# A change to a kernel

A Trainium2 kernel in raw Bass. Each change is traced through the code before it is run; then its result is given, and at the end why.

## The inputs

From the reference program:

~~~python
kernel_name = 'mk_decoder_preln_d1_seqx_r2_1687d3'
~~~

The reference program's inputs, by name, type and shape:

~~~text
x: float32 [16, 100, 512]
ctx_768: float32 [16, 722, 384]
L0_attn_Wq: float32 [512, 512]
L0_attn_bq: float32 [512]
L0_attn_Wk: float32 [512, 512]
L0_attn_bk: float32 [512]
L0_attn_Wv: float32 [512, 512]
L0_attn_bv: float32 [512]
L0_attn_Wo: float32 [512, 512]
L0_attn_bo: float32 [512]
L0_xattn_q_w: float32 [512, 512]
L0_xattn_q_b: float32 [512]
L0_xattn_kv_w: float32 [384, 1024]
L0_xattn_kv_b: float32 [1024]
L0_xattn_proj_w: float32 [512, 512]
L0_xattn_proj_b: float32 [512]
L0_ffn_gate_w: float32 [8, 512]
L0_ffn_gate_b: float32 [8]
L0_ffn_expert_w: float32 [8, 512, 512]
L0_ffn_expert_b: float32 [8, 512]
~~~

## The kernel

This version passes the check below. Parts that the changes do not touch are left out, as marked.

~~~python
from contextlib import ExitStack
import concourse.bass as bass
import numpy as np
from concourse import mybir
F32 = mybir.dt.float32
F16 = mybir.dt.float16
ALU = mybir.AluOpType
ACT = mybir.ActivationFunctionType
AXIS = mybir.AxisListType
P = 128
B, L, D = 16, 100, 512
LC, DC = 722, 384
H, DH = 16, 32
E = 8
T = B * L
# ... lines 16 to 25 stand in the diff
PSCALE = 1.0 / (WSCALE * WSCALE)
SOFT = PSCALE / float(np.sqrt(DH))
# ... lines 28 to 50 stand in the diff
EXP_STEPS = (5, 6)
SUM_STEPS = (6, 7)
EARLY = 11
EXTRA_CHUNKS = {
    B - 1: {0: ["FG0", "FW0"], 1: ["FW1"], 2: ["FW2", "FW3"], **{t + 3: [f"FX{t}"] for t in range(EARLY)},
            15: ["FL0"]},
# ... lines 57 to 64 stand in the diff
class Iteration:
    def __init__(self, n, odd, cross=True, prep=True, tail=True):
        self.n, self.odd, self.cross, self.prep, self.tail = n, odd, cross, prep, tail
# ... lines 68 to 79 left out
        prep = head
# ... lines 81 to 94 left out
        before = self.done(chunk) - 4
        return None if isinstance(before, int) and before <= 0 else before
    def done(self, chunk):
        return self._before(0) + self.order.index(chunk) + 1
# ... lines 99 to 102 left out
def build_layer(nc, x, ctx, sWq, sbq, sWk, sbk, sWv, sbv, sWo, sbo, cWq, cbq, cWkv, cbkv, cWp, cbp,
                gW, gb, eW, eb, rope, x2_dram, out):
    with ExitStack() as stack:
        def sb(name, shape, dt=F32):
            return stack.enter_context(nc.sbuf_tensor(name, shape, dt))
        def sem(name):
            return stack.enter_context(nc.semaphore(name))
# ... lines 110 to 112 left out
        w_kv = sb("w_kv", [P, KC, 2, 2 * D], F16)
        ident = sb("ident", [P, P])
# ... lines 115 to 121 stand in the diff
        x_in = sb("x_in", [L, D])
        x_norm = sb("x_norm", [L, D])
        x_mid = [sb(f"x_mid{i}", [L, D]) for i in range(2)]
# ... lines 125 to 129 left out
        tmp_q, tmp_k = sb("tmp_q", [P, KD, L]), sb("tmp_k", [P, KD, L])
        split_qk = sb("split_qk", [P, 4, KD, L], F16)
        stack_q = [sb(f"stack_q{i}", [3 * DH, H, L], F16) for i in range(2)]
        sv = sb("sv", [L, H, 2, DH], F16)
        c_raw = sb("c_raw", [CW, CT, DC])
        c_flat = c_raw[:].rearrange("p t c -> p (t c)")
        s_sc = c_flat[0:L, 0:H * L].rearrange("q (g c) -> q g c", g=4)
# ... lines 137 to 149 stand in the diff
        arena = sb("arena", [P, 2, H, LC], F16)
        stack_k = [arena[0:3 * DH, i] for i in range(2)]
# ... lines 152 to 158 stand in the diff
        raw_loaded = [sem(f"raw_loaded{i}") for i in range(5)]
        kv_loaded, p_loaded = sem("kv_loaded"), sem("p_loaded")
        wT_ready, wT_high, wT_low = sem("wT_ready"), sem("wT_high"), sem("wT_low")
        w_high, w_low = sem("w_high"), sem("w_low")
        x_loaded, ctx_loaded = sem("x_loaded"), sem("ctx_loaded")
        chunk_ready, chunk_high, chunk_out = sem("chunk_ready"), sem("chunk_high"), sem("chunk_out")
# ... lines 165 to 167 left out
        qk_rotated, qk_high, qk_split = (sem(n) for n in ("qk_rotated", "qk_high", "qk_split"))
        cq_high, cq_split = sem("cq_high"), sem("cq_split")
        s_max_done, s_shifted, s_exp, s_sum_done, s_rinv_done, s_scaled = (
            sem(n) for n in ("s_max_done", "s_shifted", "s_exp", "s_sum_done", "s_rinv_done", "s_scaled"))
        cq_stacked = [sem(f"cq_stacked{c}") for c in range(HT)]
# ... lines 173 to 184 stand in the diff
            if not isinstance(value, int):
                engine.sem_inc(wait_over, 1)
        def split3(pe, out_ap, pairs):
            last = None
            for i, (a, b) in enumerate(pairs):
                for j, (pa, pb) in enumerate(((0, 0), (0, 1), (1, 0))):
                    last = pe.matmul(out_ap, a(pa), b(pb), start=(i == 0 and j == 0),
                                     stop=(i == len(pairs) - 1 and j == 2))
            return last
# ... lines 194 to 209 left out
        g_raw, g_T, g_bias = x_in[0:E], sb("g_T", [P, 2, KD, E], F16), sb("g_bias", [P, E])
# ... lines 211 to 216 left out
        e_bias = c_flat[0:E, TT * P:TT * P + D]
        y_zeroed, g_loaded = sem("y_zeroed"), sem("g_loaded")
# ... lines 219 to 222 left out
        tokT_ready, tokT_out, eb_ready, eb_out = (sem(n) for n in ("tokT_ready", "tokT_out", "eb_ready", "eb_out"))
        e_T, e_high, e_low = sem("e_T"), sem("e_high"), sem("e_low")
        g_now_set, y_ready, y_done, y_stored = (sem(n) for n in ("g_now_set", "y_ready", "y_done", "y_stored"))
# ... lines 226 to 232 stand in the diff
            with engine.Fori(0, (E - 4) // 2) as i:
# ... lines 234 to 237 left out
        def load_expert(sp, e, odd):
            sp.dma_start(raw_e[odd], eW[e].rearrange("(o p) h -> p o h", p=P)).then_inc(e_loaded[odd], 16)
        def load_y(sp, t):
            n = min(P, T - t * P)
            sp.wait_ge(x2_stored, 16 * ((t * P + n - 1) // L + 1))
            if t == TT - 1:
                sp.wait_ge(y_zeroed, 1)
            sp.dma_start(y[0:n, t], x2_dram.rearrange("b l d -> (b l) d")[t * P:t * P + n]).then_inc(y_loaded[t], 16)
# ... lines 246 to 403 left out
        def ffn_norm(pool, it, t):
            pool.wait_ge(f_stats, t + 1)
            pool.tensor_scalar(nmean3[:, t:t + 1], moments3[:, t, 0:1], -1.0, None, ALU.mult).then_inc(f_half, 1)
            pool.tensor_scalar(rstd3[:, t:t + 1], moments3[:, t, 1:2], EPS, None, ALU.add).then_inc(f_half, 1)
            pool.wait_ge(f_half, 2 * t + 2)
            pool.tensor_tensor(rstd3[:, t:t + 1], rstd3[:, t:t + 1], half[:], ALU.pow).then_inc(f_rstd, 1)
            pool.wait_ge(f_rstd, t + 1)
            if t >= 2:
                before = it if f"FX{t - 2}" in it.order else Iteration(B - 1, True, prep=False)
                pool.wait_ge(chunk_out, before.done(f"FX{t - 2}"))
            pool.tensor_scalar(y_norm[t % 2], y[:, t], nmean3[:, t:t + 1], rstd3[:, t:t + 1], ALU.add, ALU.mult)\
                .then_inc(f_norm, 1)
# ... lines 416 to 426 left out
        def load_x(sp, m):
            sp.dma_start(x_in[:], x[m]).then_inc(x_loaded, 16)
        def load_ctx(sp, m):
# ... lines 430 to 468 stand in the diff
                sp.wait_ge(chunk_out, it.done("OP"))
                load_expert(sp, 0, 0)
                sp.dma_start(g_raw, gW).then_inc(g_loaded, 16)
                for t in range(EARLY - 1):
                    load_y(sp, t)
                sp.wait_ge(g_loaded, 16)
                sp.dma_start(e_bias, eb).then_inc(g_loaded, 16)
        @block.sync
        def _(sp):
            raw = flat32[:, 0:5 * KD * D].rearrange("p (w k f) -> p w k f", w=5, k=KD)
            load_x(sp, 0)
            sp.dma_start(raw[:, 0], sWq.rearrange("(k p) f -> p k f", p=P)).then_inc(raw_loaded[0], 16)
            sp.dma_start(rope_t[:], rope).then_inc(const_loaded, 16)
            for i, b in enumerate((sbq, sbk, cbq, cbkv[0:D], sbv, cbkv[D:2 * D])):
                sp.dma_start(b_rows[KD * i:KD * (i + 1)], b.rearrange("(m p) -> m p", p=P)).then_inc(const_loaded, 16)
            for dst, b in ((b_so, sbo), (b_cp, cbp)):
# ... lines 485 to 491 stand in the diff
            sp.dma_start(raw_kv, cWkv.rearrange("(k p) f -> p k f", p=P)).then_inc(kv_loaded, 16)
# ... lines 493 to 497 left out
        def pe_chunk(pe, it, name):
# ... lines 499 to 560 left out
            elif name in ("OP", "TP"):
                pe.wait_ge(chunk_out, it.done("SO" if name == "OP" else "TT"))
                w = w_self["o"] if name == "OP" else w_cross["p"]
                last = split3(pe, f[0:L, 0:D], [(lambda p, k=k: oT[:, p, k], lambda p, k=k: w[:, k, p])
                                                for k in range(KD)])
            elif kind == "CX":
# ... lines 567 to 574 stand in the diff
                pe.wait_ge(chunk_out, it.done("CX5"))
                o, hf = i // 2, i % 2
                last = split3(pe, f[:, 0:HC],
                              [(lambda p, k=k: w_kv[:, k, p, o * P:(o + 1) * P],
                                lambda p, k=k: cT[:, k, p, hf * HC:(hf + 1) * HC]) for k in range(KC)])
            elif kind == "FG":
                pe.wait_ge(g_loaded, 16)
                for k in range(KD):
                    last = pe.transpose(f[:, k * E:(k + 1) * E], g_raw[:, k * P:(k + 1) * P], ident[0:E, 0:E])
            elif kind == "FW":
                pe.wait_ge(e_loaded[0], 16)
# ... lines 586 to 596 left out
            elif kind == "CV":
# ... lines 598 to 605 stand in the diff
            g = H * n + h
            if not (isinstance(g, int) and g < 1):
                pe.wait_ge(exp_done, g)
            if h < HT:
                pe.wait_ge(k_stacked[h], 16 * 3 * (n + 1))
                pe.wait_ge(cq_stacked[h], 16 * 3 * (n + 1))
            for hf in range(2):
                last = pe.matmul(score[0:L, hf, 0:HC], stack_q[odd][:, h],
# ... lines 614 to 637 stand in the diff
            for h in range(H):
                if isinstance(n, int) and n == B and h == H - 1:
                    pe.wait_ge(chunk_out, it.all_before())
                    for t in range(AHEAD):
# ... lines 642 to 659 stand in the diff
        @block.tensor
        def _(pe):
# ... lines 662 to 665 left out
            for i in range(4 * KD):
# ... lines 667 to 672 left out
                for o in range(KD):
# ... lines 674 to 680 stand in the diff
            if name not in SPLIT:
# ... lines 682 to 690 left out
            elif kind == "SP":
                if i % 2 == 0:
# ... lines 693 to 699 stand in the diff
                        act.wait_ge(k_stacked[c], 16 * 3 * (it.n + 1))
                op = act.activation(split_k[:, 0, i // 2, (i % 2) * HC:(i % 2 + 1) * HC], f[:, 0:HC],
# ... lines 702 to 704 left out
            elif kind == "FW":
                op = act.activation(wT_e[0][:, i, 0], f[:, 0:D], ACT.Copy, scale=WSCALE)
# ... lines 707 to 723 stand in the diff
            for h in range(H):
                if isinstance(n, int) and n < 0 and 1 <= h < 4:
                    w, src, loaded = cross_weights[h - 1]
                    act.wait_ge(loaded, 16)
                    act.activation(w[:, :, 0], src, ACT.Copy, scale=WSCALE).then_inc(w_high, 1)
                if isinstance(n, int) and n == B and h == ROUTE_STEP:
# ... lines 730 to 740 stand in the diff
                        for name in it.steps[h][int(what):][:1]:
# ... lines 742 to 748 left out
        def _(act):
            raw = flat32[:, 0:5 * KD * D].rearrange("p (w k f) -> p w k f", w=5, k=KD)
            for i in range(4 * KD):
                act.wait_ge(wT_ready, i + 1)
# ... lines 753 to 758 stand in the diff
            w, src, _ = cross_weights[i]
            dve.wait_ge(w_high, i + 1)
            dve.scalar_tensor_tensor(w[:, :, 1], src, WSCALE, w[:, :, 0], ALU.mult, ALU.subtract).then_inc(w_low, 1)
        def dve_chunk(dve, it, name):
# ... lines 763 to 770 left out
            def low(dst, src, high):
                return dve.tensor_tensor(dst, src, high, ALU.subtract)
# ... lines 773 to 778 left out
                op = dve.tensor_tensor((tmp_q if name == "SQ" else tmp_k)[:],
                                       f[:, 0:KD * L].rearrange("p (k l) -> p k l", k=KD),
                                       b_part[:, int(name == "SK")].unsqueeze(2).to_broadcast([P, KD, L]), ALU.add)
# ... lines 782 to 803 left out
            elif name == "TP":
                buf = x_mid[not it.odd]
# ... lines 806 to 813 stand in the diff
                                              split_k[:, 0, i // 2, c], ALU.add, ALU.subtract)
# ... lines 815 to 823 left out
            elif kind == "FL":
                t = slice(0, EARLY) if i == 0 else slice(EARLY, TT)
                op = dve.scalar_tensor_tensor(gates[:, t], f[:, t.start * E:t.stop * E]
                                              .rearrange("p (t e) -> p t e", e=E), 1.0 / WSCALE,
# ... lines 828 to 834 stand in the diff
            dve.wait_ge(score_ready, g + 1)
            if not (isinstance(g, int) and g < 2 * H):
                dve.wait_ge(exp_done, g - H)
            dve.tensor_reduce(c_max[:, int(odd), h:h + 1], score[0:L, :, 0:HC], AXIS.XY, ALU.max)\
               .then_inc(max_done, 1)
# ... lines 840 to 849 stand in the diff
                dve.wait_ge(c_out_done, n)
# ... lines 851 to 860 stand in the diff
            dve.bn_stats(stats[0:L], src).then_inc(bn_done, 1)
            wait_alone(dve, bn_done, count + 1)
# ... lines 863 to 870 left out
        def dve_iteration(dve, it):
            n, m = it.n, it.n + 1
            begun = not (isinstance(n, int) and n <= 0)
            for h in range(H):
# ... lines 875 to 880 left out
                elif isinstance(n, int) and n == B and h == H - 1:
                    for t in range(EARLY, TT):
                        ffn_stats(dve, t)
# ... lines 884 to 923 stand in the diff
                i = int(name[2])
                dve.wait_ge(chunk_out, it.done(name))
# ... lines 926 to 931 left out
        def _(dve):
# ... lines 933 to 944 stand in the diff
            dve.tensor_scalar(b_part[:].rearrange("p b k -> p (b k)"), psum[:, 7, 0:6 * KD], WSCALE, None, ALU.mult)\
# ... lines 946 to 952 left out
            for i in range(4 * KD):
                dve.wait_ge(wT_high, i + 1)
                w = w_self["qkvo"[i // KD]]
                dve.scalar_tensor_tensor(w[:, i % KD, 1], psum[:, i % 8], WSCALE, w[:, i % KD, 0],
# ... lines 957 to 963 stand in the diff
            pool.wait_ge(ln_shift, 2 * count + 2)
            pool.tensor_tensor(rstd[0:L], shift[0:L, 1:2], half[0:L], ALU.pow).then_inc(ln_rstd, 1)
# ... lines 966 to 973 stand in the diff
        def pool_split_q(pool, count):
# ... lines 975 to 1034 stand in the diff
        "L0_xattn_proj_w", "L0_xattn_proj_b", "L0_ffn_gate_w", "L0_ffn_gate_b", "L0_ffn_expert_w",
# ... lines 1036 to 1057 left out
~~~

## The check

Each version is built for the chip and then run in the instruction-level simulator with its race detector on. The run must end, and the outputs must be finite and agree with the reference within bounds. A version can fail by a data race, a semaphore race, a deadlock, NaN or inf, wrong values, a read of memory that it has not written, or a refusal by the build. The simulator fills memory that was never written with NaN and refuses most reads of bytes that still belong to an earlier tile.

## Change 1, to the kernel above

~~~diff
--- before.py
+++ after.py
@@ -16,10 +16,13 @@
 KD, KC = D // P, DC // P
 HT = P // DH
 CT = 6
-CW = 121
-LCP = CT * CW
+CW = 128
+CLAST = LC - (CT - 1) * CW
 HC = LC // 2
-HP = LCP // 2
+HP = CT * CW // 2
+PR = 112
+PT = 2 * CT * PR
+LAG = 3
 TT = (T + P - 1) // P
 TLAST = T - (TT - 1) * P
 WSCALE = 32.0
@@ -28,23 +31,22 @@
 EPS = 1e-5
 MASKED = -1e30
 BANK = 512
-OCOL = 304
 KLOW, KHIGH, QLOW, QHIGH = range(4)
 STEP_CHUNKS = [
     ["X1T", "CX0", "SQ"],
-    ["CX1", "SK"],
-    ["CX2", "CX3", "SV"],
-    ["CX4", "CX5", "TT"],
-    ["SS0", "SS1", "TP"],
-    ["SS2", "SS3", "CK0"],
-    ["CV0", "CK1"],
-    ["SP0", "SP1", "CK2"],
-    ["SP2", "SP3", "CK3"],
-    ["CK4", "SO"],
-    ["CK5", "OP"],
-    ["CK6", "CK7"],
-    ["X2T", "CV1", "CQ"],
-    ["CV2", "CV3"],
+    ["CX1", "SK", "CX2"],
+    ["CX3", "SV"],
+    ["CX4", "CX5", "CK0"],
+    ["CK1", "SS0", "SS1", "CK2"],
+    ["TT", "CK3", "SS2", "SS3"],
+    ["TP"],
+    ["CV0", "CK4"],
+    ["SP0", "SP1", "CV1"],
+    ["SP2", "SP3", "CK5"],
+    ["SO", "CK6"],
+    ["OP"],
+    ["CK7", "CV2"],
+    ["X2T", "CV3", "CQ"],
     ["CV4"],
     ["CV5"],
 ]
@@ -57,8 +59,8 @@
     -1: {3: ["BV0", "BV1"]},
     B: {15: [f"FX{t}" for t in range(EARLY, TT)] + ["FL1"]},
 }
-PE_ORDER = "0SOT123"
-ACT_ORDER = "0PE123"
+PE_ORDER = "0SO123"
+ACT_ORDER = "0E1H23"
 DVE_ORDER = "M0L123"
 SPLIT = ("X1T", "SV", "SP0", "SP1", "SP2", "SP3", "SO", "X2T", "TT") + tuple(
     [f"CX{c}" for c in range(6)] + ["FG0"] + [f"FW{k}" for k in range(KD)] + [f"FX{t}" for t in range(TT)] + [f"CK{c}" for c in range(8)] + [f"CV{c}" for c in range(6)])
@@ -115,7 +117,6 @@
         mask = sb("mask", [L, L])
         rope_t = sb("rope_t", [P, L])
         b_part = sb("b_part", [P, 6, KD])
-        b_rows = sb("b_rows", [6 * KD, P])
         b_value = sb("b_value", [P, 2, 2, KD], F16)
         b_so, b_cp = sb("b_so", [L, D]), sb("b_cp", [L, D])
         half = sb("half", [P, 1])
@@ -137,13 +138,15 @@
         s_scT = s_sc.bitcast(F16)
         s_max, s_sum, s_rinv = sb("s_max", [L, H]), sb("s_sum", [L, H]), sb("s_rinv", [L, H])
         oT = xT
-        cT = sb("cT", [P, KC, 2, LCP], F16)
+        cT = sb("cT", [P, KC, 2, LC], F16)
         split_k = sb("split_k", [P, 2, KD, LC], F16)
         cv_all = [sb(f"cv{i}", [P, CT * H * 2 * DH], F16) for i in range(2)]
-        cv = [c[0:CW].rearrange("k (t h p d) -> k t h p d", t=CT, h=H, p=2) for c in cv_all]
-        prob = [sb(f"prob{i}", [L, LCP]) for i in range(2)]
-        probT_all = sb("probT", [CW, 2 * CT * L + P - L], F16)
-        probT = probT_all[:, 0:2 * CT * L].rearrange("k (p c) -> k p c", p=2)
+        cv = [c[:].rearrange("k (t h p d) -> k t h p d", t=CT, h=H, p=2) for c in cv_all]
+        prob = [sb(f"prob{i}", [L, LC]) for i in range(2)]
+        b_rows = prob[0][0:6 * KD, 0:P]
+        prob16 = sb("prob16", [PR, 2, 2, CT * CW], F16)
+        probT_all = sb("probT", [P, 2, PT + P - L - (PR - L)], F16)
+        probT = [probT_all[:, i, 0:PT].rearrange("k (t q) -> k t q", q=PR) for i in range(2)]
         c_max, c_bias, c_sum = (sb(n, [L, 2, H]) for n in ("c_max", "c_bias", "c_sum"))
         c_rinv = sb("c_rinv", [L, H])
         c_out = sb("c_out", [L, D])
@@ -152,7 +155,7 @@
         flat32 = arena[:].rearrange("p a h c -> p (a h c)").bitcast(F32)
         psum = stack.enter_context(nc.psum_tensor("psum", [P, 8, BANK], F32))
         score = psum[:, 0:2]
-        pT = psum[:, 4:6]
+        head_out = psum[:, 4:6, 0:4 * 2 * DH]
         filler = [psum[:, b] for b in (6, 7, 2, 3)]
         const_loaded, setup_done, ident_done = sem("const_loaded"), sem("setup_done"), sem("ident_done")
         bias_ready_T, bias_done = sem("bias_ready_T"), sem("bias_done")
@@ -173,12 +176,13 @@
         k_stacked = [sem(f"k_stacked{c}") for c in range(HT)]
         score_ready, max_done, bias_ready, exp_done = (
             sem(n) for n in ("score_ready", "max_done", "bias_ready", "exp_done"))
-        pT_ready, pT_high, pT_low, pT_out, head_done = (
-            sem(n) for n in ("pT_ready", "pT_high", "pT_low", "pT_out", "head_done"))
-        c_rinv_done, c_summed, c_out_done = sem("c_rinv_done"), sem("c_summed"), sem("c_out_done")
+        prob_high, prob_low, head_done, heads_summed = (
+            sem(n) for n in ("prob_high", "prob_low", "head_done", "heads_summed"))
+        prob_turned = [sem(f"prob_turned{i}") for i in range(2)]
+        c_rinv_done, c_out_done = sem("c_rinv_done"), sem("c_out_done")
         bv_high, bv_split = sem("bv_high"), sem("bv_split")
         x2_stored = sem("x2_stored")
-        probT_padded = sem("probT_padded")
+        prob_padded = sem("prob_padded")
         wait_over = sem("wait_over")
         def wait_alone(engine, semaphore, value):
             engine.wait_ge(semaphore, value)
@@ -226,7 +230,7 @@
         rank_set = sem("rank_set")
         last_it = Iteration(B, False, cross=False, prep=False)
         ALL_CHUNKS = last_it.all_before() + len(last_it.order)
-        ROUTE_STEP = 5
+        ROUTE_STEP = 7
         ROUTED = 20
         def experts(engine, body):
             body(0, 0, 0, True)
@@ -430,39 +434,61 @@
             full = CT - 1
             sp.dma_start(c_raw[:, 0:full], ctx[m, 0:full * CW].rearrange("(t p) c -> p t c", p=CW))\
               .then_inc(ctx_loaded, 16)
-            sp.dma_start(c_raw[0:LC - full * CW, full], ctx[m, full * CW:LC]).then_inc(ctx_loaded, 16)
+            sp.dma_start(c_raw[0:CLAST, full], ctx[m, full * CW:LC]).then_inc(ctx_loaded, 16)
+        def stack_keys(sp, odd_m, c):
+            for r, part in enumerate((0, 0, 1)):
+                sp.dma_start(stack_k[odd_m][DH * r:DH * (r + 1), c::HT],
+                             split_k[DH * c:DH * (c + 1), part]).then_inc(k_stacked[c], 16)
+        def stack_queries(sp, odd_m, c):
+            for r, slot in enumerate((QHIGH, QLOW, QHIGH)):
+                sp.dma_start(stack_q[odd_m][DH * r:DH * (r + 1), c::HT],
+                             split_qk[DH * c:DH * (c + 1), slot]).then_inc(cq_stacked[c], 16)
+        def turn_probs(sp, n, h):
+            g = H * n + h
+            if not (isinstance(g, int) and g < 2):
+                wait_alone(sp, head_done, g - 1)
+            wait_alone(sp, prob_low, g + 1)
+            sp.dma_start_transpose(out=probT[h % 2], in_=prob16[:, h % 2].rearrange("q p k -> q (p k)"))\
+              .then_inc(prob_turned[h % 2], 16)
         def sync_iteration(sp, it):
             n, m = it.n, it.n + 1
-            if it.tail:
-                wait_alone(sp, chunk_out, it.done("TP"))
-                sp.dma_start(x2_dram[n - 1], x_mid[1 if not it.odd else 0][:]).then_inc(x2_stored, 16)
-                if isinstance(n, int) and n == B - 1:
-                    sp.wait_ge(head_done, H * n)
-                    load_expert(sp, 1, 1)
-                    load_y(sp, EARLY - 1)
-                elif isinstance(n, int) and n == B:
-                    for t in range(EARLY, TT):
-                        load_y(sp, t)
-            if it.prep and not (isinstance(n, int) and n == B - 2):
-                wait_alone(sp, chunk_out, it.done("SO"))
-                load_ctx(sp, n + 2)
-            if it.prep:
-                odd_m = not it.odd
-                if not (isinstance(n, int) and n == B - 2):
-                    wait_alone(sp, chunk_out, it.done("OP"))
-                    load_x(sp, n + 2)
-                if it.tail:
-                    wait_alone(sp, score_ready, H * n)
-                wait_alone(sp, chunk_out, it.done(f"CK{2 * KD - 1}"))
-                for c in range(HT):
-                    for r, part in enumerate((0, 0, 1)):
-                        sp.dma_start(stack_k[odd_m][DH * r:DH * (r + 1), c::HT],
-                                     split_k[DH * c:DH * (c + 1), part]).then_inc(k_stacked[c], 16)
-                wait_alone(sp, cq_split, m + 1)
-                for c in range(HT):
-                    for r, slot in enumerate((QHIGH, QLOW, QHIGH)):
-                        sp.dma_start(stack_q[odd_m][DH * r:DH * (r + 1), c::HT],
-                                     split_qk[DH * c:DH * (c + 1), slot]).then_inc(cq_stacked[c], 16)
+            odd_m = not it.odd
+            for h in range(H):
+                if h == 0 and it.cross:
+                    wait_alone(sp, cq_split, m)
+                    for c in range(2, HT):
+                        stack_queries(sp, it.odd, c)
+                if h == 7 and it.tail:
+                    wait_alone(sp, chunk_out, it.done("TP"))
+                    sp.dma_start(x2_dram[n - 1], x_mid[1 if not it.odd else 0][:]).then_inc(x2_stored, 16)
+                    if isinstance(n, int) and n == B - 1:
+                        sp.wait_ge(head_done, H * n)
+                        load_expert(sp, 1, 1)
+                        load_y(sp, EARLY - 1)
+                    elif isinstance(n, int) and n == B:
+                        for t in range(EARLY, TT):
+                            load_y(sp, t)
+                if it.prep and not (isinstance(n, int) and n == B - 2):
+                    if h == 11:
+                        wait_alone(sp, chunk_out, it.done("SO"))
+                        load_ctx(sp, n + 2)
+                    if h == 12:
+                        wait_alone(sp, chunk_out, it.done("OP"))
+                        load_x(sp, n + 2)
+                if it.prep:
+                    if h == 13:
+                        if it.tail:
+                            wait_alone(sp, score_ready, H * n)
+                        wait_alone(sp, chunk_out, it.done(f"CK{2 * KD - 1}"))
+                    if h in (13, 14):
+                        for c in range(2 * (h - 13), 2 * (h - 12)):
+                            stack_keys(sp, odd_m, c)
+                    if h == 15:
+                        wait_alone(sp, cq_split, m + 1)
+                        for c in range(2):
+                            stack_queries(sp, odd_m, c)
+                if it.cross:
+                    turn_probs(sp, n, h)
             if isinstance(n, int) and n == B - 2:
                 for c in range(HT):
                     sp.wait_ge(k_stacked[c], 16 * 3 * B)
@@ -485,7 +511,6 @@
                 sp.dma_start(dst[:], b.partition_broadcast(L)).then_inc(const_loaded, 16)
             sp.dma_start(g_bias[:], gb.partition_broadcast(P)).then_inc(const_loaded, 16)
             sp.dma_start(raw[:, 1], sWk.rearrange("(k p) f -> p k f", p=P)).then_inc(raw_loaded[1], 16)
-            sp.wait_ge(setup_done, 2)
             load_ctx(sp, 0)
             for i, w in ((2, sWv), (3, sWo)):
                 sp.dma_start(raw[:, i], w.rearrange("(k p) f -> p k f", p=P)).then_inc(raw_loaded[i], 16)
@@ -567,8 +592,9 @@
                 pe.wait_ge(ctx_loaded, 16 * 2 * (m + 1))
                 k, hf = i // 2, i % 2
                 for j in range(3):
-                    last = pe.transpose(f[:, j * CW:(j + 1) * CW], c_raw[:, 3 * hf + j, k * P:(k + 1) * P],
-                                        ident[0:CW, 0:CW])
+                    r = CLAST if 3 * hf + j == CT - 1 else CW
+                    last = pe.transpose(f[:, j * CW:j * CW + r], c_raw[0:r, 3 * hf + j, k * P:(k + 1) * P],
+                                        ident[0:r, 0:r])
             elif kind == "CK":
                 if isinstance(it.n, int) and it.n < 0:
                     pe.wait_ge(w_low, 1)
@@ -598,8 +624,9 @@
                 if isinstance(it.n, int) and it.n < 0:
                     pe.wait_ge(w_low, 1)
                 pe.wait_ge(chunk_out, it.done("CX5"))
-                last = split3(pe, f[0:CW, 0:D],
-                              [(lambda p, k=k: cT[:, k, p, i * CW:(i + 1) * CW],
+                r = CLAST if i == CT - 1 else CW
+                last = split3(pe, f[0:r, 0:D],
+                              [(lambda p, k=k: cT[:, k, p, i * CW:i * CW + r],
                                 lambda p, k=k: w_kv[:, k, p, D:2 * D]) for k in range(KC)])
             last.then_inc(chunk_ready, 1)
         def pe_scores(pe, n, odd, h):
@@ -614,24 +641,19 @@
                                  stack_k[odd][:, h, hf * HC:(hf + 1) * HC], start=True, stop=True)
             last.then_inc(score_ready, 1)
         def pe_head_out(pe, n, odd, h):
-            pe.wait_ge(pT_out, H * n + h + 1)
-            o = OCOL + 2 * DH * (h % 2)
+            g, group = H * n + h, 4 * n + h // 4
+            if h % 4 == 0 and not (isinstance(group, int) and group < 2):
+                pe.wait_ge(heads_summed, group - 1)
+            pe.wait_ge(prob_turned[h % 2], 16 * (H // 2 * n + h // 2 + 1))
+            o = 2 * DH * (h % 4)
             for t in range(CT):
+                r = CLAST if t == CT - 1 else CW
                 for p in range(2):
-                    c = (p * CT + t) * L
-                    last = pe.matmul(pT[:, h % 4 // 2, o:o + 2 * DH], probT_all[:, c:c + P],
-                                     cv[odd][:, t, h].rearrange("k p d -> k (p d)"),
+                    c = (p * CT + t) * PR
+                    last = pe.matmul(head_out[:, h // 4 % 2, o:o + 2 * DH], probT_all[0:r, h % 2, c:c + P],
+                                     cv[odd][0:r, t, h].rearrange("k p d -> k (p d)"),
                                      start=t + p == 0, stop=t + p == CT)
             last.then_inc(head_done, 1)
-        def pe_transpose_probs(pe, n, h):
-            g = H * n + h
-            pe.wait_ge(exp_done, g + 1)
-            if not (isinstance(g, int) and g < 1):
-                pe.wait_ge(pT_out, g)
-            for t in range(CT):
-                last = pe.transpose(pT[0:CW, t // 3, (t % 3) * L:(t % 3 + 1) * L],
-                                    prob[h % 2][:, t * CW:(t + 1) * CW], ident[0:L, 0:L])
-            last.then_inc(pT_ready, 1)
         def pe_iteration(pe, it):
             n = it.n
             begun = not (isinstance(n, int) and n <= 0)
@@ -642,18 +664,13 @@
                         pe_tile(pe, 0, 0, t)
                 for what in PE_ORDER:
                     if what == "S":
-                        if it.cross and h + 1 < H:
-                            pe_scores(pe, n, it.odd, h + 1)
-                        elif h + 1 == H and it.prep:
-                            pe_scores(pe, n + 1, not it.odd, 0)
+                        if it.cross:
+                            pe_scores(pe, n, it.odd, h)
                     elif what == "O":
-                        if h == 0 and begun:
-                            pe_head_out(pe, n - 1, not it.odd, H - 1)
-                        elif h > 0 and it.cross:
-                            pe_head_out(pe, n, it.odd, h - 1)
-                    elif what == "T":
-                        if it.cross:
-                            pe_transpose_probs(pe, n, h)
+                        if h < LAG and begun:
+                            pe_head_out(pe, n - 1, not it.odd, H + h - LAG)
+                        elif h >= LAG and it.cross:
+                            pe_head_out(pe, n, it.odd, h - LAG)
                     else:
                         for name in it.steps[h][int(what):][:1]:
                             pe_chunk(pe, it, name)
@@ -674,7 +691,7 @@
                     last = pe.transpose(psum[:, i % 8, o * P:(o + 1) * P], raw[:, w, o, k * P:(k + 1) * P], ident[:])
                 last.then_inc(wT_ready, 1)
             pe.wait_ge(wT_low, 4 * KD)
-            pe.wait_ge(probT_padded, 1)
+            pe.wait_ge(prob_padded, 2)
             pipeline(pe, lambda it: pe_iteration(pe, it))
             ffn_tensor(pe)
         def act_chunk(act, it, name):
@@ -693,7 +710,8 @@
                     act.wait_ge(s_sum_done, 2 * (it.n + 1) + i // 2 + 1)
                 op = act.activation(s_scT[:, i, 0:4 * L], f[0:L, 0:4 * L], ACT.Copy)
             elif kind == "CX":
-                op = act.activation(cT[:, i // 2, 0, (i % 2) * HP:(i % 2 + 1) * HP], f[:, 0:HP], ACT.Copy)
+                w = HP if i % 2 == 0 else LC - HP
+                op = act.activation(cT[:, i // 2, 0, (i % 2) * HP:(i % 2) * HP + w], f[:, 0:w], ACT.Copy)
             elif kind == "CK":
                 if i == 0 and not (isinstance(it.n, int) and it.n < 0):
                     for c in range(HT):
@@ -707,17 +725,23 @@
             elif kind == "FX":
                 op = act.activation(xT3[i][:, 0].rearrange("p k t -> p (k t)"), f[:, 0:KD * P], ACT.Copy)
             elif kind == "CV":
-                op = act.activation(cv[not it.odd][:, i, :, 0], f[0:CW, 0:D].rearrange("k (h d) -> k h d", h=H), ACT.Copy)
+                r = CLAST if i == CT - 1 else CW
+                op = act.activation(cv[not it.odd][0:r, i, :, 0], f[0:r, 0:D].rearrange("k (h d) -> k h d", h=H), ACT.Copy)
             op.then_inc(chunk_high, 1)
         def act_exp(act, n, odd, h):
-            act.wait_ge(bias_ready, H * n + h + 1)
-            act.activation(prob[h % 2][:, 0:LC].rearrange("q (a k) -> q a k", a=2), score[0:L, :, 0:HC],
+            g = H * n + h
+            if not (isinstance(g, int) and g < 2):
+                act.wait_ge(prob_low, g - 1)
+            act.wait_ge(bias_ready, g + 1)
+            act.activation(prob[h % 2][:].rearrange("q (a k) -> q a k", a=2), score[0:L, :, 0:HC],
                            ACT.Exp, bias=c_bias[:, int(odd), h:h + 1], scale=SOFT,
                            accum_out=c_sum[:, int(odd), h:h + 1]).then_inc(exp_done, 1)
         def act_probs_high(act, n, h):
-            act.wait_ge(pT_ready, H * n + h + 1)
-            act.activation(probT[:, 0].rearrange("k (a c) -> k a c", a=2), pT[0:CW, :, 0:3 * L], ACT.Copy)\
-               .then_inc(pT_high, 1)
+            g = H * n + h
+            if not (isinstance(g, int) and g < 2):
+                act.wait_ge(prob_turned[h % 2], 16 * (H // 2 * n + h // 2))
+            act.wait_ge(exp_done, g + 1)
+            act.activation(prob16[0:L, h % 2, 0, 0:LC], prob[h % 2][:], ACT.Copy).then_inc(prob_high, 1)
         cross_weights = ((w_kv, raw_kv, kv_loaded), (w_cross["q"], raw_q, raw_loaded[4]), (w_cross["p"], raw_p, p_loaded))
         def act_iteration(act, it):
             n = it.n
@@ -730,11 +754,9 @@
                     act_route(act, 0)
                 for what in ACT_ORDER:
                     if what == "E":
-                        if it.cross and h + 1 < H:
-                            act_exp(act, n, it.odd, h + 1)
-                        elif h + 1 == H and it.prep:
-                            act_exp(act, n + 1, not it.odd, 0)
-                    elif what == "P":
+                        if it.cross:
+                            act_exp(act, n, it.odd, h)
+                    elif what == "H":
                         if it.cross:
                             act_probs_high(act, n, h)
                     else:
@@ -753,6 +775,7 @@
                 act.activation(w_self["qkvo"[i // KD]][:, i % KD, 0], psum[:, i % 8], ACT.Copy, scale=WSCALE)\
                    .then_inc(wT_high, 1)
             act.wait_ge(bias_done, 1)
+            act.wait_ge(prob_padded, 2)
             pipeline(act, lambda it: act_iteration(act, it))
             ffn_scalar(act)
         def dve_cross_weights(dve, i):
@@ -806,8 +829,9 @@
                 dve.wait_ge(x_biased, 2 * n)
                 op = dve.scalar_tensor_tensor(buf[:], f[0:L, 0:D], PSCALE, buf[:], ALU.mult, ALU.add)
             elif kind == "CX":
-                c = slice((i % 2) * HP, (i % 2 + 1) * HP)
-                op = low(cT[:, i // 2, 1, c], f[:, 0:HP], cT[:, i // 2, 0, c])
+                w = HP if i % 2 == 0 else LC - HP
+                c = slice((i % 2) * HP, (i % 2) * HP + w)
+                op = low(cT[:, i // 2, 1, c], f[:, 0:w], cT[:, i // 2, 0, c])
             elif kind == "CK":
                 c = slice((i % 2) * HC, (i % 2 + 1) * HC)
                 op = dve.scalar_tensor_tensor(split_k[:, 1, i // 2, c], f[:, 0:HC], b_part[:, 3, i // 2:i // 2 + 1],
@@ -828,7 +852,8 @@
                                               g_bias[:].unsqueeze(1).to_broadcast([P, t.stop - t.start, E]),
                                               ALU.mult, ALU.add)
             elif kind == "CV":
-                op = low(cv[odd_m][:, i, :, 1], f[0:CW, 0:D].rearrange("k (h d) -> k h d", h=H), cv[odd_m][:, i, :, 0])
+                r = CLAST if i == CT - 1 else CW
+                op = low(cv[odd_m][0:r, i, :, 1], f[0:r, 0:D].rearrange("k (h d) -> k h d", h=H), cv[odd_m][0:r, i, :, 0])
             op.then_inc(chunk_out, 1)
         def dve_max(dve, n, odd, h):
             g = H * n + h
@@ -840,10 +865,6 @@
             dve.wait_ge(max_done, g + 1)
             dve.tensor_scalar(c_bias[:, int(odd), h:h + 1], c_max[:, int(odd), h:h + 1], -SOFT, None, ALU.mult)\
                .then_inc(bias_ready, 1)
-        def dve_probs_low(dve, n, h):
-            dve.wait_ge(pT_high, H * n + h + 1)
-            return dve.tensor_tensor(probT[:, 1].rearrange("k (a c) -> k a c", a=2), pT[0:CW, :, 0:3 * L],
-                                     probT[:, 0].rearrange("k (a c) -> k a c", a=2), ALU.subtract)
         def dve_inverse(dve, n, odd):
             dve.wait_ge(exp_done, H * n + H)
             if not (isinstance(n, int) and n < 1):
@@ -851,10 +872,10 @@
             dve.reciprocal(c_rinv[:], c_sum[:, int(odd)]).then_inc(c_rinv_done, 1)
         def dve_heads_sum(dve, n, group):
             dve.wait_ge(head_done, H * n + 4 * group + 4)
-            parts = pT[0:L, :, OCOL:OCOL + 4 * DH].rearrange("q a (b p d) -> q a b p d", p=2, d=DH)
-            return dve.tensor_reduce(
-                c_out[:, 4 * DH * group:4 * DH * (group + 1)].rearrange("q (a b d) -> q a b d", a=2, b=2),
-                parts.rearrange("q a b p d -> q a b d p"), AXIS.X, ALU.add)
+            dve.tensor_reduce(
+                c_out[:, 4 * DH * group:4 * DH * (group + 1)].rearrange("q (h d) -> q h d", h=4),
+                head_out[0:L, group % 2].rearrange("q (h p d) -> q h d p", h=4, p=2), AXIS.X, ALU.add)\
+               .then_inc(heads_summed, 1)
         def dve_stats(dve, src, count):
             if not (isinstance(count, int) and count < 1):
                 dve.wait_ge(ln_shift, 2 * count)
@@ -884,40 +905,34 @@
                 if isinstance(n, int) and n == B and h == ROUTE_STEP:
                     dve.wait_ge(chunk_out, it.all_before())
                     dve_route(dve, 0)
-                if h in SUM_STEPS and it.prep:
-                    i = SUM_STEPS.index(h)
-                    dve.wait_ge(s_exp, 2 * m + i + 1)
-                    dve.tensor_reduce(s_sum[:, 8 * i:8 * i + 8],
-                                      s_sc[:, 2 * i:2 * i + 2].rearrange("q g (j k) -> q (g j) k", j=4),
-                                      AXIS.X, ALU.add).then_inc(s_sum_done, 1)
-                    dve.wait_ge(s_sum_done, 2 * m + i + 1)
-                    dve.reciprocal(s_rinv[:, 8 * i:8 * i + 8], s_sum[:, 8 * i:8 * i + 8]).then_inc(s_rinv_done, 1)
                 for what in DVE_ORDER:
                     if what == "M":
-                        if it.cross and h + 1 < H:
-                            dve_max(dve, n, it.odd, h + 1)
-                        elif h + 1 == H and it.prep:
-                            dve_max(dve, n + 1, not it.odd, 0)
+                        if it.cross:
+                            dve_max(dve, n, it.odd, h)
                     elif what == "L":
-                        dve_head(dve, it, h, begun)
+                        dve_heads(dve, it, h, begun)
+                        if h in SUM_STEPS and it.prep:
+                            dve_self_sums(dve, m, SUM_STEPS.index(h))
                     else:
                         for name in it.steps[h][int(what):][:1]:
                             dve_prep(dve, it, name)
                 if h == H - 2 and it.prep and not (isinstance(n, int) and n == B - 2):
                     dve.wait_ge(x_loaded, 16 * (n + 3))
                     dve_stats(dve, x_in[:], 2 * m + 2)
-        def dve_head(dve, it, h, begun):
+        def dve_heads(dve, it, h, begun):
             n = it.n
-            if it.cross:
-                if h % 4 == 0 and (h > 0 or begun):
-                    dve_probs_low(dve, n, h).then_inc(pT_low, 1)
-                    dve_heads_sum(dve, n - (h == 0), (h // 4 + 3) % 4).then_inc(pT_out, 1)
-                else:
-                    dve_probs_low(dve, n, h).then_inc(pT_out, 1)
-            elif h == 0 and begun:
-                dve_heads_sum(dve, n - 1, 3).then_inc(c_summed, 1)
-            if h == 0 and begun:
+            if h == LAG - 1 and begun:
+                dve_heads_sum(dve, n - 1, 3)
                 dve_inverse(dve, n - 1, not it.odd)
+            elif h >= LAG + 3 and (h - LAG) % 4 == 3 and it.cross:
+                dve_heads_sum(dve, n, (h - LAG) // 4)
+        def dve_self_sums(dve, m, i):
+            dve.wait_ge(s_exp, 2 * m + i + 1)
+            dve.tensor_reduce(s_sum[:, 8 * i:8 * i + 8],
+                              s_sc[:, 2 * i:2 * i + 2].rearrange("q g (j k) -> q (g j) k", j=4),
+                              AXIS.X, ALU.add).then_inc(s_sum_done, 1)
+            dve.wait_ge(s_sum_done, 2 * m + i + 1)
+            dve.reciprocal(s_rinv[:, 8 * i:8 * i + 8], s_sum[:, 8 * i:8 * i + 8]).then_inc(s_rinv_done, 1)
         def dve_prep(dve, it, name):
             dve_chunk(dve, it, name)
             if name[:2] == "SS":
@@ -933,12 +948,9 @@
             raw = flat32[:, 0:5 * KD * D].rearrange("p (w k f) -> p w k f", w=5, k=KD)
             dve.memset(ident[:], 0.0).then_inc(ident_done, 1)
             dve.memset(mask[:], 0.0).then_inc(setup_done, 1)
-            dve.memset(c_raw[96:CW, CT - 1], 0.0).then_inc(setup_done, 1)
-            for i in range(2):
-                last = dve.memset(prob[i][:, LC:LCP], 0.0)
-            last.then_inc(setup_done, 1)
             dve.memset(half[:], -0.5).then_inc(setup_done, 1)
-            dve.memset(probT_all[:, 2 * CT * L:], 0.0).then_inc(probT_padded, 1)
+            dve.memset(prob16[:], 0.0).then_inc(prob_padded, 1)
+            dve.memset(probT_all[:, :, PT:], 0.0).then_inc(prob_padded, 1)
             for e in range(E):
                 dve.memset(rank[:, e:e + 1], float(E - e)).then_inc(rank_set, 1)
             dve.wait_ge(bias_ready_T, 1)
@@ -957,7 +969,7 @@
                                          ALU.mult, ALU.subtract).then_inc(wT_low, 1)
             pipeline(dve, lambda it: dve_iteration(dve, it))
             ffn_vector(dve)
-        def pool_norm(pool, src, count, x_bias):
+        def pool_norm(pool, src, count):
             wait_alone(pool, stats_done, count + 1)
             pool.tensor_scalar(shift[0:L, 0:1], moments[0:L, 0:1], -1.0, None, ALU.mult).then_inc(ln_shift, 1)
             pool.tensor_scalar(shift[0:L, 1:2], moments[0:L, 1:2], EPS, None, ALU.add).then_inc(ln_shift, 1)
@@ -966,8 +978,6 @@
             wait_alone(pool, ln_rstd, count + 1)
             pool.tensor_scalar(x_norm[:], src, shift[0:L, 0:1], rstd[0:L, 0:1], ALU.add, ALU.mult)\
                 .then_inc(norm_done, 1)
-            if not (isinstance(count, int) and count == 0):
-                pool_bias(pool, src, count, x_bias)
         def pool_bias(pool, src, count, x_bias):
             pool.wait_ge(norm_done, count + 1)
             pool.tensor_tensor(src, src, x_bias[:], ALU.add).then_inc(x_biased, 1)
@@ -975,60 +985,90 @@
             pool.tensor_copy(split_qk[:, QHIGH], tmp_q[:]).then_inc(cq_high, 1)
             pool.wait_ge(cq_high, count + 1)
             return pool.tensor_tensor(split_qk[:, QLOW], tmp_q[:], split_qk[:, QHIGH], ALU.subtract)
+        def pool_rotate(pool, it, which, part):
+            name = ("SQ", "SK")[which]
+            count = 2 * (it.n + 1) + which
+            tmp, high, low = ((tmp_q, QHIGH, QLOW), (tmp_k, KHIGH, KLOW))[which]
+            rotation = rope_t[:].unsqueeze(1).to_broadcast([P, KD, L])
+            if part == 0:
+                pool.wait_ge(chunk_out, it.done(name))
+                if which == 0 and not (isinstance(it.n, int) and it.n < 0):
+                    for c in range(HT):
+                        pool.wait_ge(cq_stacked[c], 16 * 3 * (it.n + 1))
+                pool.tensor_tensor(split_qk[:, high], tmp[:], rotation, ALU.mult).then_inc(qk_high, 1)
+            elif part == 1:
+                pool.wait_ge(qk_high, count + 1)
+                pool.tensor_tensor(tmp[:], tmp[:], rotation, ALU.mult).then_inc(qk_rotated, 1)
+            else:
+                pool.wait_ge(qk_rotated, count + 1)
+                pool.tensor_tensor(split_qk[:, low], tmp[:], split_qk[:, high], ALU.subtract).then_inc(qk_split, 1)
+        def pool_self_shift(pool, m, g):
+            pool.wait_ge(s_max_done, 4 * m + g + 1)
+            scores = s_sc[:, g].rearrange("q (j k) -> q j k", j=4)
+            pool.tensor_tensor(scores, scores, s_max[:, 4 * g:4 * g + 4].unsqueeze(2).to_broadcast([L, 4, L]),
+                               ALU.subtract).then_inc(s_shifted, 1)
+        def pool_self_scale(pool, m, g):
+            pool.wait_ge(s_rinv_done, 2 * m + g // 2 + 1)
+            probs = s_sc[:, g].rearrange("q (j k) -> q j k", j=4)
+            pool.tensor_tensor(probs, probs, s_rinv[:, 4 * g:4 * g + 4].unsqueeze(2).to_broadcast([L, 4, L]),
+                               ALU.mult).then_inc(s_scaled, 1)
+        def pool_heads_scale(pool, n):
+            pool.wait_ge(c_rinv_done, n)
+            pool.wait_ge(heads_summed, 4 * n)
+            heads = c_out[:].rearrange("q (h d) -> q h d", h=H)
+            pool.tensor_tensor(heads, heads, c_rinv[:].unsqueeze(2).to_broadcast([L, H, DH]), ALU.mult)\
+                .then_inc(c_out_done, 1)
+        def pool_probs_low(pool, n, h):
+            pool.wait_ge(prob_high, H * n + h + 1)
+            pool.tensor_tensor(prob16[0:L, h % 2, 1, 0:LC], prob[h % 2][:], prob16[0:L, h % 2, 0, 0:LC],
+                               ALU.subtract).then_inc(prob_low, 1)
         def pool_iteration(pool, it):
             n, m = it.n, it.n + 1
             begun = not (isinstance(n, int) and n <= 0)
-            if it.prep:
-                for i, name in enumerate(("SQ", "SK")):
-                    tmp, high, low = ((tmp_q, QHIGH, QLOW), (tmp_k, KHIGH, KLOW))[i]
-                    rotation = rope_t[:].unsqueeze(1).to_broadcast([P, KD, L])
-                    pool.wait_ge(chunk_out, it.done(name))
-                    if i == 0 and not (isinstance(n, int) and n < 0):
-                        for c in range(HT):
-                            pool.wait_ge(cq_stacked[c], 16 * 3 * m)
-                    pool.tensor_tensor(split_qk[:, high], tmp[:], rotation, ALU.mult).then_inc(qk_high, 1)
-                    pool.wait_ge(qk_high, 2 * m + i + 1)
-                    pool.tensor_tensor(tmp[:], tmp[:], rotation, ALU.mult).then_inc(qk_rotated, 1)
-                    pool.wait_ge(qk_rotated, 2 * m + i + 1)
-                    pool.tensor_tensor(split_qk[:, low], tmp[:], split_qk[:, high], ALU.subtract)\
-                        .then_inc(qk_split, 1)
-            if isinstance(n, int) and n < 0:
-                pool.wait_ge(chunk_out, it.done("BV1"))
-                pool_bias(pool, x_in[:], 0, b_so)
-            if begun:
-                pool.wait_ge(c_rinv_done, n)
-                pool.wait_ge(pT_out, H * n + 1) if it.cross else pool.wait_ge(c_summed, 1)
-                heads = c_out[:].rearrange("q (h d) -> q h d", h=H)
-                pool.tensor_tensor(heads, heads, c_rinv[:].unsqueeze(2).to_broadcast([L, H, DH]), ALU.mult)\
-                    .then_inc(c_out_done, 1)
-            if isinstance(n, int) and n >= B - 1:
-                for t in (range(EARLY) if n == B - 1 else range(EARLY, TT)):
-                    ffn_norm(pool, it, t)
-            if it.prep:
-                for g in range(4):
-                    pool.wait_ge(s_max_done, 4 * m + g + 1)
-                    scores = s_sc[:, g].rearrange("q (j k) -> q j k", j=4)
-                    pool.tensor_tensor(scores, scores, s_max[:, 4 * g:4 * g + 4].unsqueeze(2).to_broadcast([L, 4, L]),
-                                       ALU.subtract).then_inc(s_shifted, 1)
-                for g in range(4):
-                    pool.wait_ge(s_rinv_done, 2 * m + g // 2 + 1)
-                    probs = s_sc[:, g].rearrange("q (j k) -> q j k", j=4)
-                    pool.tensor_tensor(probs, probs, s_rinv[:, 4 * g:4 * g + 4].unsqueeze(2).to_broadcast([L, 4, L]),
-                                       ALU.mult).then_inc(s_scaled, 1)
-                pool_norm(pool, x_mid[not it.odd][:], 2 * m + 1, b_cp)
-                wait_alone(pool, chunk_out, it.done("CQ"))
-                pool_split_q(pool, m).then_inc(cq_split, 1)
-                if not (isinstance(n, int) and n == B - 2):
-                    pool_norm(pool, x_in[:], 2 * m + 2, b_so)
+            more = it.prep and not (isinstance(n, int) and n == B - 2)
+            for h in range(H):
+                if it.prep:
+                    if h == 0 and not (isinstance(n, int) and n < 0):
+                        pool_bias(pool, x_in[:], 2 * m, b_so)
+                    if 1 <= h <= 3:
+                        for i in (2 * h - 2, 2 * h - 1):
+                            pool_rotate(pool, it, i // 3, i % 3)
+                    if h == 4 and isinstance(n, int) and n < 0:
+                        pool.wait_ge(chunk_out, it.done("BV1"))
+                        pool_bias(pool, x_in[:], 0, b_so)
+                    if h in (5, 6):
+                        for g in (2 * h - 10, 2 * h - 9):
+                            pool_self_shift(pool, m, g)
+                    if h in (7, 8):
+                        for g in (2 * h - 14, 2 * h - 13):
+                            pool_self_scale(pool, m, g)
+                    if h == 12:
+                        pool_norm(pool, x_mid[not it.odd][:], 2 * m + 1)
+                    if h == 13:
+                        pool_bias(pool, x_mid[not it.odd][:], 2 * m + 1, b_cp)
+                    if h == 14:
+                        wait_alone(pool, chunk_out, it.done("CQ"))
+                        pool_split_q(pool, m).then_inc(cq_split, 1)
+                    if h == 15 and more:
+                        pool_norm(pool, x_in[:], 2 * m + 2)
+                if h == 4 and begun:
+                    pool_heads_scale(pool, n)
+                if isinstance(n, int) and n == B - 1 and 1 <= h <= EARLY:
+                    ffn_norm(pool, it, h - 1)
+                if isinstance(n, int) and n == B and h == H - 1:
+                    for t in range(EARLY, TT):
+                        ffn_norm(pool, it, t)
+                if it.cross:
+                    pool_probs_low(pool, n, h)
         @block.gpsimd
         def _(pool):
             pool.wait_ge(ident_done, 1)
             pool.affine_select(out=ident[:], in_=ident[:], compare_op=ALU.not_equal, fill=1.0, base=0,
                                pattern=[[-1, P]], channel_multiplier=1).then_inc(ident_done, 1)
-            pool.wait_ge(setup_done, 4)
+            pool.wait_ge(setup_done, 2)
             pool.affine_select(out=mask[:], in_=mask[:], compare_op=ALU.is_ge, fill=MASKED, base=0,
                                pattern=[[-1, L]], channel_multiplier=1).then_inc(setup_done, 1)
-            pool_norm(pool, x_in[:], 0, b_so)
+            pool_norm(pool, x_in[:], 0)
             pipeline(pool, lambda it: pool_iteration(pool, it))
 _INS = ["x", "ctx_768", "L0_attn_Wq", "L0_attn_bq", "L0_attn_Wk", "L0_attn_bk", "L0_attn_Wv", "L0_attn_bv",
         "L0_attn_Wo", "L0_attn_bo", "L0_xattn_q_w", "L0_xattn_q_b", "L0_xattn_kv_w", "L0_xattn_kv_b",
~~~

### Trace

1. Hunks in order.
   - Constants: CW 121→128, CLAST = 722−640 = 82, HP = 384, PR = 112, PT = 1344, LAG = 3.
   - `STEP_CHUNKS` is redistributed, and `PE_ORDER` and `ACT_ORDER` change.
   - Buffers: `b_rows` moves into `prob[0]`, `cT` and `prob` become LC wide, `prob16` is new, `probT_all` is doubled, and `head_out` takes banks 4 and 5.
   - Semaphores: the `pT_*` set is replaced by `prob_high/low`, `prob_turned[2]`, `heads_summed` and `prob_padded`.
   - `ROUTE_STEP` becomes 7.
   - The SP program becomes per-head and gains `turn_probs` (DMA transpose).
   - CX and CV use ragged tiles.
   - PE: the score lookahead is gone and head output lags by 3. ACT, DVE and Pool are rescheduled per head.
   - Setup: two `setup_done` increments are removed.

2. Geometry. `probT[i]` is [128, 12, 112] and `prob16[:, i]` is [112, 1536] with 1536 = 12·128. Column t·128+k of the input lands at (k, t, q), which matches `c = (p * CT + t) * PR`. The last c is 11·112 = 1232, and 1232+128 = 1360, the allocated width 1344+128−100−12 = 1360. The tail of 16 columns is zeroed by `dve.memset(probT_all[:, :, PT:], 0.0)`, and PE waits `prob_padded` 2. Rows 100..111 of `prob16` come from its full memset, and ACT also waits 2. The last tile reads rows 0:82 of `probT` and `cv`, both written. Every byte read has a writer.

3. Is the transpose legal? The Trainium skill's DMA page asks for SP or ACT issue, a 2-byte dtype, partitions a multiple of 16, an SBUF destination and 32-byte alignment. SP issues it, fp16, 112 = 7·16. Row pieces are 224 = 7·32 bytes, the second buffer is 2720 = 85·32 bytes on, and the source half is 3072 bytes. Only SP transposes, so a second transposing stream does not arise in the printed lines.

4. Probability ring. `act_exp` for g waits `prob_low` g−1, so head g−2 is consumed. `act_probs_high` waits `prob_turned[h % 2]` ≥ 16(8n + h//2), exactly the earlier turns of that parity. For n=0, h=2 that is 16. `turn_probs` waits `head_done` g−1 and `prob_low` g+1. `pe_head_out` waits 16(8n + h//2 + 1). For g=2: head 0 is output at PE step 3, and turn(2) follows. PE step 4 reads head 1, already turned. ACT at step 4 wants turn(2), needing PE step 3 only. No cycle here.

5. Banks 4/5. Group G waits `heads_summed` G−1, so group G−2 is read. Sums fall at steps 6, 10, 14 and next step 2, each with four heads done (step 6: heads 0..3). `start=t + p == 0` clears bits of finished groups only, leaving their data, as the PSUM page states. `stop` is true once, at t=5, p=1. Is `c_out` overwritten while TT reads it? DVE handles TT in step 5 after `chunk_ready`, and the group 0 sum comes in step 6. This closes.

6. SP queue. At h=15 queries c=0,1 are issued, before turn(15), which needs head 13 from PE step 0 of the next iteration. That PE step needs `cq_stacked[0]` only. Queries 2,3 follow at SP h=0, needed at PE step 2. Keys go at h=13, 14 after CK7 (step 12). No cycle.

7. Setup. `setup_done` now reaches 2 from DVE (mask, half), then 3 from Pool. Pool's wait of 2 covers both. A wait for 5 could sit in unprinted lines, but none is printed. `b_rows` in `prob[0]` is dead before `act_exp`, since ACT waits `bias_done`.

8. SBUF growth. `prob16` adds 6144 bytes, `probT_all` goes 2960→5440, `b_rows` frees 512. That is about 8 KB, and the total cannot be formed from the printed lines.

9. Chunk lists. All three engines dispatch with `for name in it.steps[h][int(what):][:1]`, one entry per digit, and `PE_ORDER = "0SO123"`, `ACT_ORDER = "0E1H23"` and `DVE_ORDER = "M0L123"` hold digits 0..3 only. A step can therefore run at most four chunks. Does any exceed that? Steps 4 and 5 list four each. The first iteration has `-1: {3: ["BV0", "BV1"]}` as extras. Old step 3 was CX4, CX5, TT. Iteration −1 has no tail, so TT falls away, leaving CX4, CX5, BV0, BV1: exactly four. New step 3 is `["CX4", "CX5", "CK0"]`. CK0 is preparation for m=0 and must stay, giving CX4, CX5, CK0, BV0, BV1: five. The fifth, BV1, has index 4, which no digit reaches.

10. Could the merge avoid this? The constructor body that joins extras to steps is left out. But BV1 must be in `it.order`, since Pool waits `it.done("BV1")` at h=4 and `done` uses `self.order.index(chunk)`. If extras are appended to the step, BV1 is counted and never issued. If they are placed in front, CK0 is the one skipped, with the same count error.

11. Consequence. `chunk_ready` and `chunk_out` run one behind `done()` after step 3 of iteration −1. Pool's wait for BV1 is met one chunk late, by CK1. The filler wait of `done - 4` has slack, so PE goes on past CK1, SS0 and further. If the consumers wait `chunk_ready` at `done(name)` (those lines are left out), each chunk is taken only after the next one is ready.

12. Following to the block: steps 10 and 11 are SO, CK6, then OP. PE's OP does `pe.wait_ge(chunk_out, it.done("SO"))`. With the shift, that value needs CK6's `chunk_out`. CK6's consumer wants a `chunk_ready` count that only OP supplies. OP waits on CK6 and CK6 waits on OP: a cycle. Even if a consumer count were looser, SP's `wait_alone(sp, chunk_out, it.done(...))` and later waits stay one increment short, and the last `done()` total is never reached.

13. Weighing. Rings, banks, transpose shapes and SP order close. The fault met is the five-entry step in iteration −1 against four dispatch digits, certain on every schedule if extras join the step as the list structure shows. It skews the chunk counters until a wait cannot be met. The unprinted merge is the remaining doubt. The forecast is a hang.

Verdict before the run: it deadlocks (chance of passing: 35 in 100).

### Result

The version deadlocked.

~~~text
DeadlockException: Deadlock detected!
simulate(): machine quiescent with 34 timeline(s) still parked — deadlock:
  core 0 I-11219: parked on SemWait { wait: SyncWait { sync_type: semaphore, id: 133, ant_name: Some("s_max_done"), wait_mode: sem_ge_imm, wait_value: Some(1), wait_reg: None }, receive_overhead_ns: 35 }
  core 0 I-1219: parked on SemWait { wait: SyncWait { sync_type: semaphore, id: 121, ant_name: Some("chunk_out"), wait_mode: sem_ge_imm, wait_value: Some(15), wait_reg: None }, receive_overhead_ns: 12 }
  core 0 I-74: parked on SemWait { wait: SyncWait { sync_type: semaphore, id: 121, ant_name: Some("chunk_out"), wait_mode: sem_ge_imm, wait_value: Some(29), wait_reg: None }, receive_overhead_ns: 0 }
[cut]
~~~

## Trying a fix

Step 9 found it. As counts of `chunk_out`, 15 is `it.done("SS0")` and 29 is `it.done("SO")`; BV1 (13) is counted, never issued, so the count stops at 14 and likely DVE starves `s_max_done` 1. Digit 4 must be dispatched; the message is cut.

~~~diff
--- before.py
+++ after.py
@@ -60,7 +60,7 @@
     B: {15: [f"FX{t}" for t in range(EARLY, TT)] + ["FL1"]},
 }
-PE_ORDER = "0SO123"
-ACT_ORDER = "0E1H23"
-DVE_ORDER = "M0L123"
+PE_ORDER = "0SO1234"
+ACT_ORDER = "0E1H234"
+DVE_ORDER = "M0L1234"
 SPLIT = ("X1T", "SV", "SP0", "SP1", "SP2", "SP3", "SO", "X2T", "TT") + tuple(
     [f"CX{c}" for c in range(6)] + ["FG0"] + [f"FW{k}" for k in range(KD)] + [f"FX{t}" for t in range(TT)] + [f"CK{c}" for c in range(8)] + [f"CV{c}" for c in range(6)])
~~~

Every engine now reaches index 4, so all five chunks of step 3 in iteration −1 run in the order that `done()` counts. Shorter steps give an empty slice there, so nothing else moves. BV1 still comes before SS0 and after the third cross weight, and Pool's wait at h=4 can be met. No memory is added. The remaining risk is a race or wrong value in the new transposed path, hidden until now by the early hang. Chance of passing: 77 in 100.

The patched version deadlocked.

~~~text
DeadlockException: Deadlock detected!
simulate(): machine quiescent with 29 timeline(s) still parked — deadlock:
  core 0 I-10556: parked on SemWait { wait: SyncWait { sync_type: semaphore, id: 166, ant_name: Some("y_loaded0"), wait_mode: sem_ge_imm, wait_value: Some(16), wait_reg: None }, receive_overhead_ns: 7 }
  core 0 I-10558: parked on DeviceAcquire { device: Engine { engine: DVE, component: WAIT_STAGE }, role: OTHER, parts: DeviceParts { mask: 65535, mode: 0 } }
  core 0 I-10559: parked on DeviceAcquire { device: Engine { engine: DVE, component: WAIT_STAGE }, role: OTHER, parts: DeviceParts { mask: 65535, mode: 0 } }
  core 0 I-10561: parked on DeviceAcquire { device: Engine { engine: DVE, component: WAIT_STAGE }, role: OTHER, parts: DeviceParts { mask: 65535, mode: 0 } }
[cut]
~~~

### A second try, on top of the first

The first fault is gone: iteration −1 now runs through, and a second fault that it hid shows. The cut message has `y_loaded0` waiting for 16; the next three entries only queue for DVE's wait stage. `load_y(sp, 0)` stands after SP's head loop at n = B−2. The last `turn_probs` there has g = 16·14+15 = 239 and waits `head_done` 238, so head 13. With LAG 3, PE outputs that head at step 0 of iteration B−1. `PE_ORDER` runs FG0 there first, and FG0 waits `g_loaded` 16, which SP loads after that turn. PE and SP wait on each other; DVE starves. The per-head turns set this off. The loads must precede that turn. Moving FG0 alone would likely leave more such waits; SP's loads at h = 7 wait on no later turn.

~~~diff
--- before.py
+++ after.py
@@ -488,5 +488,5 @@
                         for c in range(2):
                             stack_queries(sp, odd_m, c)
-                if it.cross:
+                if it.cross and not (isinstance(n, int) and n == B - 2 and h == H - 1):
                     turn_probs(sp, n, h)
             if isinstance(n, int) and n == B - 2:
@@ -500,4 +500,5 @@
                 sp.wait_ge(g_loaded, 16)
                 sp.dma_start(e_bias, eb).then_inc(g_loaded, 16)
+                turn_probs(sp, n, H - 1)
         @block.sync
         def _(sp):
~~~

SP now loads the gate, expert 0 and y tiles 0 to 9 before turn 239. Their waits need OP, the finished key copies and x2 stores up to image 12, all earlier than that turn, so FG0 can run and head 13 follows. The turn count per parity is unchanged. The loads keep the guards they had in the passing kernel. The risk is a race or another wait in the left-out tail of the program. Chance of passing: 75 in 100.

The patched version passed the check.

The run confirms both repairs together in the simulator; the patched version was not run on a chip. The two patches together cure the missing dispatch and the cycle, but the second puts the last turn of B−2 behind the loads and their `g_loaded` wait. "Every engine" is three: PE, ACT, DVE. "BV1 (13) is counted, never issued" guesses the left-out merge. "The loads must precede that turn" is too strong: outputting head 13 before FG0 would also break the cycle (not run). The second message shows only DVE's wait: the entries of PE and SP are cut, and that FG0 comes first in that step rests on the left-out constructor.

## Why change 1 failed

Both rules come from the code. An order string must hold a digit for every chunk of a step that `done()` counts and that its engine acts on; before the change, step 3 without TT had four. A queue runs in order, so nothing placed behind a wait may be needed to meet it; before, SP held no per-head turns ahead of the loads. A chip would hang too (not run): in the first fault no instruction supplies the missing increment, and in the second the load that supplies it stands behind a wait that needs it.

The trace in hindsight. Step 9 decided the first fault. Step 12 is false: "OP waits on CK6 and CK6 waits on OP". DVE blocks itself right after SS0, so OP is never reached. Step 8 is false in "probT_all goes 2960→5440": the old size is (1200+28)·2 = 2456 bytes. Step 6 is false in "That PE step needs `cq_stacked[0]` only": at B−1 that step starts with FG0, which needs `g_loaded`. Its scores wait for `k_stacked[0]` as well. So step 6's "No cycle." and step 13's claim that SP order closes fall too, as the second hang and the pass after turn 239 was moved bear out.

Steps 10 and 11 rested on the unprinted merge and on guessed consumer waits. The first message settles that the skipped chunk is counted and that TT and TP are absent in iteration −1; whether BV1 or CK0 is the one skipped stays open. The patched version supports the closings on rings, banks, transpose and space in the simulator only.

To carry over. When chunks are redistributed over steps that a fixed string of digits dispatches, count the entries of every step with its extras merged and absent chunks removed, in the first and last iterations too, then find the first wait on `done()` after an overflow. When waits enter a queue, check that nothing behind them is needed to meet them, across the iteration boundary too.
